# A change to a kernel

A Trainium2 kernel in Tile. Each change is traced through the code before it is run; then its result is given, and at the end why.

## The inputs

From the reference program:

~~~python
kernel_name = 'mk_gnn_ffn_d4_gnn_r16_cf23c2'
~~~

The reference program's inputs, by name, type and shape:

~~~text
x: float32 [625, 512]
src: int32 [10000]
dst: int32 [10000]
edge_weight: float32 [10000]
L0_gnn_W: float32 [512, 512]
L0_gnn_b: float32 [512]
L0_ffn_ln1_g: float32 [512]
L0_ffn_ln1_b: float32 [512]
L0_ffn_Wq: float32 [512, 512]
L0_ffn_bq: float32 [512]
L0_ffn_Wk: float32 [512, 512]
L0_ffn_bk: float32 [512]
L0_ffn_Wv: float32 [512, 512]
L0_ffn_bv: float32 [512]
L0_ffn_Wo: float32 [512, 512]
L0_ffn_bo: float32 [512]
L0_ffn_gate_W: float32 [512, 8]
L0_ffn_gate_b: float32 [8]
L0_ffn_W1: float32 [8, 512, 2048]
L0_ffn_b1: float32 [8, 2048]
L0_ffn_W2: float32 [8, 2048, 512]
L0_ffn_b2: float32 [8, 512]
L1_gnn_W: float32 [512, 512]
L1_gnn_b: float32 [512]
L1_ffn_ln_g: float32 [512]
L1_ffn_ln_b: float32 [512]
L1_ffn_wg_group: float32 [512, 4]
L1_ffn_wg_inner: float32 [4, 512, 8]
L1_ffn_W1: float32 [4, 8, 512, 128]
L1_ffn_b1: float32 [4, 8, 128]
L1_ffn_W2: float32 [4, 8, 128, 512]
L1_ffn_b2: float32 [4, 8, 512]
L1_ffn_gln_g: float32 [4, 512]
L1_ffn_gln_b: float32 [4, 512]
L2_gnn_gate_W: float32 [512, 4]
L2_gnn_gate_b: float32 [4]
L2_gnn_Wl: float32 [4, 2, 512, 512]
L2_gnn_bl: float32 [4, 2, 512]
L2_gnn_Wr: float32 [4, 2, 512, 512]
L2_ffn_W_ih: float32 [4, 2048, 512]
L2_ffn_W_hh: float32 [4, 2048, 512]
L2_ffn_b_ih: float32 [4, 2048]
L2_ffn_b_hh: float32 [4, 2048]
L2_ffn_W_sel: float32 [4, 1536]
L2_ffn_b_sel: float32 [4]
L3_gnn_W1: float32 [512, 1024]
L3_gnn_b1: float32 [1024]
L3_gnn_W2: float32 [1024, 512]
L3_gnn_b2: float32 [512]
L3_ffn_pos_w: float32 [512, 1, 3]
L3_ffn_pos_b: float32 [512]
L3_ffn_qkv_w: float32 [1536, 512]
L3_ffn_qkv_b: float32 [1536]
L3_ffn_wo_w: float32 [512, 512]
L3_ffn_wo_b: float32 [512]
~~~

## The kernel

This version passes the check below. Parts that the changes do not touch are left out, as marked.

~~~python
from contextlib import ExitStack
import concourse.bass as bass
import concourse.tile as tile
from concourse import mybir
from concourse.bass import ds
from concourse._compat import with_exitstack
F32 = mybir.dt.float32
I32 = mybir.dt.int32
U32 = mybir.dt.uint32
AF = mybir.ActivationFunctionType
ALU = mybir.AluOpType
AX = mybir.AxisListType
ET = mybir.EngineType
PSUM = bass.MemoryType.PSUM
DRAM = bass.MemoryType.DRAM
N, D, P, NT = 625, 512, 125, 5
KC = D // 128
HALVES = ((0, 313), (313, 312))
EDGES = 10000
EC = EDGES // P
EPS = 1e-5
NEG = -3.0e38
FAR = -1.0e30
HEADS = 8
STEPS = 25
BLOCKS = N // STEPS
class Ctx:
    def __init__(self, tc, ins, out, stack):
        self.tc, self.nc, self.ins, self.out = tc, tc.nc, ins, out
        nc = tc.nc
        pool = lambda name, bufs, **k: stack.enter_context(tc.tile_pool(name=name, bufs=bufs, **k))
# ... lines 32 to 34 left out
        self.dram = pool("scratch", 1, space=DRAM)
        self.iota = self.keep.tile([128, N], F32, name="iota")
        nc.gpsimd.iota(self.iota, pattern=[[1, N]], base=0, channel_multiplier=0,
                       allow_small_or_imprecise_dtypes=True)
        part = self.keep.tile([128, 1], F32, name="part")
        nc.gpsimd.iota(part, pattern=[[0, 1]], base=0, channel_multiplier=1,
                       allow_small_or_imprecise_dtypes=True)
        self.ident = self.keep.tile([128, 128], F32, name="ident")
        nc.vector.tensor_scalar(self.ident, self.iota[:, :128], part, None, op0=ALU.is_equal)
        self.ones = self.keep.tile([128, 128], F32, name="ones")
        nc.vector.memset(self.ones, 1.0)
        self.x = self.keep.tile([P, NT, D], F32, name="x")
        nc.sync.dma_start(self.x, ins["x"].rearrange("(t p) d -> p t d", p=P))
        self.graph = {
            k: self.dram.tile([P, NT, N], F32, name=f"graph_{k}") for k in ("weighted", "mean", "sym")
        }
    def weight(self, src, a):
        t = self.weights.tile([128, 2048], F32, name="w")
        v = t.rearrange("p (a b) -> p a b", a=a)
        self.nc.sync.dma_start(v, src)
        return v
    def row_bcast(self, pool, src, n, name, bufs=None):
        t = pool.tile([128, n], F32, name=name, **({"bufs": bufs} if bufs else {}))
        self.nc.scalar.dma_start(t, bass.AP(tensor=src.tensor, offset=src.offset, ap=[[0, 128], [1, n]]))
        return t
    def columns(self, pool, ps, src, n, name):
        rows = self.small.tile([128, 128], F32, name="rows")
        self.nc.scalar.dma_start(rows[:n], src)
        return self.flip(pool, ps, rows, n, name)
    def flip(self, pool, ps, rows, n, name):
        pt = ps.tile([128, 512], F32, name="pt")
        self.nc.tensor.transpose(pt[:, :n], rows[:n], self.ident[:n, :n])
        t = pool.tile([128, n], F32, name=name)
        self.nc.vector.tensor_copy(t, pt[:, :n])
        return t
    def rsqrt(self, out, v, shape):
        nc = self.nc
        s = self.small.tile(shape, F32, name="rs_s", tag=f"rs_s{shape[-1]}")
        nc.scalar.activation(s, v, AF.Sqrt)
        nc.vector.reciprocal(out, s)
        nc.vector.tensor_mul(s, out, out)
        nc.vector.tensor_mul(s, s, v)
        nc.vector.tensor_scalar(s, s, -0.5, 1.5, op0=ALU.mult, op1=ALU.add)
        nc.vector.tensor_mul(out, out, s)
    def layernorm(self, dst, src, g=None, b=None):
        nc = self.nc
        st = self.small.tile([P, NT, 6], F32, name="ln_st")
        mv = self.small.tile([P, NT, 2], F32, name="ln_mv")
# ... lines 83 to 85 left out
        v = self.small.tile([P, NT], F32, name="ln_v")
        nc.vector.tensor_scalar_add(v, mv[:, :, 1], EPS)
        r = self.small.tile([P, NT], F32, name="ln_r")
# ... lines 89 to 95 left out
    def feature_major(self, ps, dst, src):
        nc = self.nc
        for t in range(NT):
            pt = ps.tile([128, 512], F32, name="pt")
            for k in range(KC):
                nc.tensor.transpose(pt[:, k * P:(k + 1) * P], src[:, t, k * 128:(k + 1) * 128],
                                    self.ident[:P, :P])
            self.copy(t, dst[:, :, t * P:(t + 1) * P], pt[:, :KC * P].rearrange("p (k n) -> p k n", k=KC))
    def copy(self, turn, dst, src):
        if turn % 2:
            self.nc.scalar.copy(dst, src)
        else:
            self.nc.vector.tensor_copy(dst, src)
    def top8(self, values, n, pool):
        nc = self.nc
        mx = pool.tile([P, n, 8], F32, name="top_v")
        at = pool.tile([P, n, 8], U32, name="top_i")
        for i in range(n):
            nc.vector.max(mx[:, i], values[:, i])
            nc.vector.max_index(at[:, i], mx[:, i], values[:, i])
        atf = pool.tile([P, n, 8], F32, name="top_f")
        nc.vector.tensor_copy(atf, at)
        return mx, atf
    def one_hot(self, out, atf, i, weight, n):
        nc = self.nc
        cols = self.iota[:P, None, :8].to_broadcast([P, n, 8])
        nc.vector.tensor_tensor(out, cols, atf[:, :, i:i + 1].to_broadcast([P, n, 8]), ALU.is_equal)
        nc.vector.tensor_tensor(out, out, weight.to_broadcast([P, n, 8]), ALU.mult)
    def load_graph(self, pool, kind):
        m = pool.tile([P, NT, N], F32, name=f"m_{kind}")
        self.nc.sync.dma_start(m, self.graph[kind])
        return m
    def aggregate(self, out, m, t, h, start=True, stop=True):
        for s in range(NT):
            self.nc.tensor.matmul(out, m[:, s, t * P:(t + 1) * P], h[:, s, :],
                                  start=start and s == 0, stop=stop and s == NT - 1)
    def aggregate_T(self, ps, dst, m, h):
        for f in range(KC):
            for i, (n0, w) in enumerate(HALVES):
                pa = ps.tile([128, 512], F32, name="pa")
                for s in range(NT):
                    self.nc.tensor.matmul(pa[:, :w], h[:, s, f * 128:(f + 1) * 128], m[:, s, n0:n0 + w],
                                          start=s == 0, stop=s == NT - 1)
                self.copy(i, dst[:, f, n0:n0 + w], pa[:, :w])
    def linear(self, out, xT, t, w, start=True, stop=True):
        k_n = w.shape[1]
        for k in range(k_n):
            self.nc.tensor.matmul(out, xT[:, k, t * P:(t + 1) * P], w[:, k, :],
                                  start=start and k == 0, stop=stop and k == k_n - 1)
    def linear_T(self, out, xT, n0, w, wt, c, start=True, stop=True):
        k_n = wt.shape[1]
        for k in range(k_n):
            self.nc.tensor.matmul(out, wt[:, k, c * 128:(c + 1) * 128], xT[:, k, n0:n0 + w],
                                  start=start and k == 0, stop=stop and k == k_n - 1)
    def attention(self, qT, kT, v, oT, scale, topk):
        nc, tc = self.nc, self.tc
        with ExitStack() as st:
            E = st.enter_context
            work = E(tc.tile_pool(name="att", bufs=2))
            stat = E(tc.tile_pool(name="att_stat", bufs=4))
            ps_s = E(tc.tile_pool(name="att_ps_s", bufs=2, space=PSUM))
            ps_t = E(tc.tile_pool(name="att_ps_t", bufs=1, space=PSUM))
            ps_o = E(tc.tile_pool(name="att_ps_o", bufs=2, space=PSUM))
            for h in range(HEADS):
                c, r = h // 2, (h % 2) * 64
                pT = work.tile([P, NT, N], F32, name="pT")
                for t in range(NT):
                    s = ps_s.tile([P, 1024], F32, name="s")
# ... lines 164 to 166 left out
                    m8 = stat.tile([P, 8], F32, name="m8")
                    nc.vector.max(m8, s[:, :N])
                    nm = stat.tile([P, 1], F32, name="nm")
                    nc.vector.tensor_scalar_mul(nm, m8[:, 0:1], -scale)
                    p = work.tile([P, N], F32, name="p")
                    tot = stat.tile([P, 1], F32, name="tot")
                    if topk:
                        nc.scalar.activation(p, s[:, :N], AF.Exp, bias=nm, scale=scale)
                        rest = work.tile([P, N], F32, name="rest")
                        nc.vector.match_replace(rest, m8, s[:, :N], NEG)
                        n8 = stat.tile([P, 8], F32, name="n8")
# ... lines 178 to 183 left out
                    rt = stat.tile([P, 1], F32, name="rt")
                    nc.vector.reciprocal(rt, tot)
                    nc.gpsimd.tensor_scalar(p, p, rt, None, op0=ALU.mult)
                    pt = ps_t.tile([P, 2, 512], F32, name="ptr")
# ... lines 188 to 193 left out
                for i, (n0, w) in enumerate(HALVES):
                    o = ps_o.tile([128, 512], F32, name="o")
# ... lines 196 to 199 left out
def graph_and_L0_gnn(C):
    nc, tc, I = C.nc, C.tc, C.ins
    with ExitStack() as st:
        E = st.enter_context
        pool = E(tc.tile_pool(name="g", bufs=1))
        hot = E(tc.tile_pool(name="g_hot", bufs=3))
        src = pool.tile([P, 2, EC], I32, name="edge_i")
        nc.sync.dma_start(src[:, 0], I["src"].rearrange("(p c) -> p c", p=P))
        nc.sync.dma_start(src[:, 1], I["dst"].rearrange("(p c) -> p c", p=P))
        ew = pool.tile([P, EC], F32, name="edge_w")
        nc.sync.dma_start(ew, I["edge_weight"].rearrange("(p c) -> p c", p=P))
        ef = pool.tile([P, 2, EC], F32, name="edge_f")
        nc.vector.tensor_copy(ef, src)
        count = pool.tile([P, NT, N], F32, name="count")
        weighted = pool.tile([P, NT, N], F32, name="weighted")
        with tc.tile_pool(name="g_ps", bufs=1, space=PSUM) as ps:
            for n0, w in ((0, 209), (209, 208), (417, 208)):
                acc = [ps.tile([P, 2, w], F32, name=f"edge_ps{t}", tag=f"edge_ps{t}") for t in range(NT)]
                for c in range(EC):
                    hs = hot.tile([P, N], F32, name="hot_src")
                    nc.vector.tensor_scalar(hs, C.iota[:P], ef[:, 0, c:c + 1], None, op0=ALU.is_equal)
                    hd = hot.tile([P, 2, w], F32, name="hot_dst", tag="hot_dst")
# ... lines 222 to 231 left out
        with tc.tile_pool(name="g_ps2", bufs=2, space=PSUM) as ps:
            dcol = pool.tile([P, NT], F32, name="dcol")
            nc.vector.reduce_sum(dcol, count, axis=AX.X)
            nc.vector.tensor_scalar_add(dcol, dcol, 1.0)
            scol = pool.tile([P, NT], F32, name="scol")
            C.rsqrt(scol, dcol, [P, NT])
            drow = pool.tile([P, N], F32, name="drow")
            for n0, w in HALVES:
                pr = ps.tile([128, 512], F32, name="pt")
# ... lines 241 to 244 left out
            inv = pool.tile([P, N], F32, name="inv")
            nc.vector.tensor_scalar_max(inv, drow, 1.0)
            nc.vector.reciprocal(inv, inv)
            m = pool.tile([P, NT, N], F32, name="m")
            nc.vector.tensor_mul(m, count, inv[:, None, :].to_broadcast([P, NT, N]))
            nc.sync.dma_start(C.graph["mean"], m)
            def symmetric(m, col, row):
                sq = C.small.tile([P, NT], F32, name="sq")
                nc.vector.tensor_mul(sq, col, col)
                for t in range(NT):
                    nc.vector.scalar_tensor_tensor(m[:, t], count[:, t], col[:, t:t + 1], row,
                                                   op0=ALU.mult, op1=ALU.mult)
                    diag = m[:, t, t * P:(t + 1) * P]
                    nc.vector.scalar_tensor_tensor(diag, C.ident[:P, :P], sq[:, t:t + 1], diag,
                                                   op0=ALU.mult, op1=ALU.add)
            nc.vector.tensor_scalar_add(drow, drow, 1.0)
            trow = pool.tile([P, N], F32, name="trow")
            C.rsqrt(trow, drow, [P, N])
            tcol = pool.tile([P, NT], F32, name="tcol")
            for t in range(NT):
                junk = C.small.tile([P, P], F32, name="junk")
                nc.vector.scalar_tensor_tensor(junk, C.ident[:P, :P], 1.0, trow[:, t * P:(t + 1) * P],
                                               op0=ALU.mult, op1=ALU.mult, accum_out=tcol[:, t:t + 1])
            sym = pool.tile([P, NT, N], F32, name="weighted")
            symmetric(sym, tcol, trow)
            nc.sync.dma_start(C.graph["sym"], sym)
            srow = pool.tile([P, N], F32, name="srow")
            for t in range(NT):
                dg = C.small.tile([P, P], F32, name="junk")
                nc.vector.tensor_scalar(dg, C.ident[:P, :P], scol[:, t:t + 1], None, op0=ALU.mult)
                pr = ps.tile([128, 512], F32, name="pt")
                nc.tensor.matmul(pr[:P, :P], C.ones[:P, :P], dg, start=True, stop=True)
                nc.vector.tensor_copy(srow[:, t * P:(t + 1) * P], pr[:P, :P])
            m0 = pool.tile([P, NT, N], F32, name="m")
            symmetric(m0, scol, srow)
            xn = pool.tile([P, NT, D], F32, name="xn")
            C.layernorm(xn, C.x)
            xT = pool.tile([128, KC, N], F32, name="xT")
# ... lines 283 to 285 left out
            h = pool.tile([P, NT, D], F32, name="h")
            for t in range(NT):
                ph = ps.tile([P, D], F32, name="ph")
                C.linear(ph, xT, t, w)
                nc.vector.tensor_add(h[:, t], ph, bias[:P])
            for t in range(NT):
                po = ps.tile([P, D], F32, name="ph")
                C.aggregate(po, m0, t, h)
                nc.vector.scalar_tensor_tensor(C.x[:, t], po, 0.0, C.x[:, t], op0=ALU.max, op1=ALU.add)
def L0_ffn(C):
    nc, tc, I = C.nc, C.tc, C.ins
    E8, FF = 8, 2048
    W = lambda name: I["L0_ffn_" + name]
    with ExitStack() as st:
        E = st.enter_context
        pool = E(tc.tile_pool(name="a", bufs=1))
        xn = pool.tile([P, NT, D], F32, name="xn")
        C.layernorm(xn, C.x)
        t_tok = pool.tile([P, NT, D], F32, name="t_tok")
        with ExitStack() as st2:
            apool = st2.enter_context(tc.tile_pool(name="aa", bufs=1))
            oT = apool.tile([128, KC, N], F32, name="oT")
            qT = apool.tile([128, KC, N], F32, name="qT")
            kT = apool.tile([128, KC, N], F32, name="kT")
            v = apool.tile([P, NT, D], F32, name="v")
            with tc.tile_pool(name="a_ps", bufs=2, space=PSUM) as ps:
                xT = apool.tile([128, KC, N], F32, name="xT")
                C.feature_major(ps, xT, xn)
                for dst, w, b in ((qT, "Wq", "bq"), (kT, "Wk", "bk")):
                    wt = C.weight(W(w).rearrange("(k p) n -> p k n", p=128), KC)
                    col = C.columns(pool, ps, W(b).rearrange("(c p) -> c p", p=128), KC, "col_" + b)
                    for c in range(KC):
                        for n0, n in HALVES:
                            pq = ps.tile([128, 512], F32, name="pq")
# ... lines 320 to 324 left out
                for t in range(NT):
                    pv = ps.tile([P, D], F32, name="pv")
# ... lines 327 to 329 left out
            with tc.tile_pool(name="a_ps2", bufs=2, space=PSUM) as ps:
                wt = C.weight(W("Wo").rearrange("(k p) n -> p k n", p=128), KC)
                bo = C.row_bcast(pool, W("bo"), D, "bias", 2)
                for t in range(NT):
                    po = ps.tile([P, D], F32, name="po")
# ... lines 335 to 340 left out
        tT = pool.tile([128, KC, N], F32, name="tT")
        sel = pool.tile([P, NT, E8], F32, name="sel")
        out = pool.tile([P, NT, D], F32, name="xn")
        with tc.tile_pool(name="a_ps3", bufs=2, space=PSUM) as ps:
            C.feature_major(ps, tT, t_tok)
            gw = pool.tile([128, KC, E8], F32, name="gw")
            nc.scalar.dma_start(gw, W("gate_W").rearrange("(k p) e -> p k e", p=128))
            gb = C.row_bcast(pool, W("gate_b"), E8, "gb")
            pg = ps.tile([P, NT, E8], F32, name="pg")
            for t in range(NT):
                C.linear(pg[:, t], tT, t, gw)
            pr = pool.tile([P, NT, E8], F32, name="probs")
            nc.vector.tensor_tensor(pr, pg, gb[:P, None, :].to_broadcast([P, NT, E8]), ALU.add)
            mx = pool.tile([P, NT], F32, name="gmax")
# ... lines 355 to 362 left out
            selT = pool.tile([E8, NT, P], F32, name="selT")
            b2 = pool.tile([E8, D], F32, name="b2")
            nc.scalar.dma_start(b2, W("b2"))
            for t in range(NT):
                pt = ps.tile([128, 512], F32, name="pt")
                nc.tensor.transpose(pt[:E8, :P], sel[:, t], C.ident[:P, :P])
                nc.vector.tensor_copy(selT[:, t], pt[:E8, :P])
                po = ps.tile([P, D], F32, name="po")
# ... lines 371 to 373 left out
        with ExitStack() as st2:
            E2 = st2.enter_context
            hid_pool = E2(tc.tile_pool(name="a_hid", bufs=3))
            ps_h = E2(tc.tile_pool(name="a_ps_h", bufs=3, space=PSUM))
            ps_o = E2(tc.tile_pool(name="a_ps_o", bufs=1, space=PSUM))
            for e in range(E8):
                acc = [ps_o.tile([P, D], F32, name=f"eo{t}") for t in range(NT)]
                for q in range(4):
                    w1 = C.weight(W("W1")[e, :, q * 512:(q + 1) * 512].rearrange("(k p) n -> p k n", p=128), KC)
                    w2 = C.weight(W("W2")[e, q * 512:(q + 1) * 512, :].rearrange("(k p) n -> p k n", p=128), KC)
                    for c in range(4):
                        f = q * 4 + c
                        hid = hid_pool.tile([128, N], F32, name="hid")
                        for n0, n in HALVES:
                            ph = ps_h.tile([128, 512], F32, name="ph")
# ... lines 389 to 399 left out
def L1_gnn(C):
    nc, tc, I = C.nc, C.tc, C.ins
    with ExitStack() as st:
        E = st.enter_context
        pool = E(tc.tile_pool(name="b", bufs=1))
        ps = E(tc.tile_pool(name="b_ps", bufs=2, space=PSUM))
        m = C.load_graph(pool, "weighted")
        xn = pool.tile([P, NT, D], F32, name="xn")
        C.layernorm(xn, C.x)
        xT = pool.tile([128, KC, N], F32, name="xT")
# ... lines 410 to 412 left out
        h = pool.tile([P, NT, D], F32, name="h")
        for t in range(NT):
            ph = ps.tile([P, D], F32, name="ph")
            C.linear(ph, xT, t, w)
            C.copy(t, h[:, t], ph)
        for t in range(NT):
            po = ps.tile([P, D], F32, name="ph")
            C.aggregate(po, m, t, h)
            y = pool.tile([P, D], F32, name="y", bufs=2)
# ... lines 422 to 424 left out
def L1_ffn(C):
    nc, tc, I = C.nc, C.tc, C.ins
    G, EX, NG = 4, 8, 5
    W = lambda name: I["L1_ffn_" + name]
    with ExitStack() as st:
        E = st.enter_context
        pool = E(tc.tile_pool(name="c", bufs=1))
        xin = pool.tile([P, NT, D], F32, name="xin")
        C.layernorm(xin, C.x)
        z = pool.tile([P, NT, D], F32, name="z")
        C.layernorm(z, xin, C.row_bcast(pool, W("ln_g"), D, "ln_g"), C.row_bcast(pool, W("ln_b"), D, "ln_b"))
        zT = pool.tile([128, KC, N], F32, name="zT")
        lg = pool.tile([P, NT, NG, EX], F32, name="lg")
        nc.vector.memset(lg, FAR)
        with tc.tile_pool(name="c_ps", bufs=2, space=PSUM) as ps:
            xT = pool.tile([128, KC, N], F32, name="xT")
            C.feature_major(ps, xT, xin)
            C.feature_major(ps, zT, z)
            wg = pool.tile([128, KC, G], F32, name="wg")
            nc.scalar.dma_start(wg, W("wg_group").rearrange("(k p) g -> p k g", p=128))
            wi = pool.tile([128, KC, G, EX], F32, name="wi")
            for g in range(G):
                nc.scalar.dma_start(wi[:, :, g], W("wg_inner")[g].rearrange("(k p) e -> p k e", p=128))
            for t in range(NT):
                pg = ps.tile([P, G], F32, name="pg")
                C.linear(pg, xT, t, wg)
                nc.vector.tensor_copy(lg[:, t, G, :G], pg)
                pi = ps.tile([P, G * EX], F32, name="pi")
# ... lines 453 to 457 left out
        s0 = pool.tile([P, n, 1], F32, name="s0")
        s1 = pool.tile([P, n, 1], F32, name="s1")
# ... lines 460 to 464 left out
        gate = pool.tile([P, n, EX], F32, name="gate")
        second = pool.tile([P, n, EX], F32, name="second")
# ... lines 467 to 469 left out
        out = pool.tile([P, NT, D], F32, name="xT")
        moe = pool.tile([P, NT, D], F32, name="moe")
        y = pool.tile([P, NT, D], F32, name="y")
        rows = E(tc.tile_pool(name="c_rows", bufs=2))
        hid_pool = E(tc.tile_pool(name="c_hid", bufs=3))
        ps_h = E(tc.tile_pool(name="c_ps_h", bufs=3, space=PSUM))
        ps_o = E(tc.tile_pool(name="c_ps_o", bufs=3, space=PSUM))
        ps_t = E(tc.tile_pool(name="c_ps_t", bufs=1, space=PSUM))
        for g in range(G):
            b2 = rows.tile([EX, D], F32, name="b2")
# ... lines 480 to 482 left out
            for t in range(NT):
                pt = ps_t.tile([EX, P], F32, name="ptg")
                nc.tensor.transpose(pt, gate[:, t * NG + g], C.ident[:P, :P])
                gT = rows.tile([EX, P], F32, name="gT")
                nc.vector.tensor_copy(gT, pt)
                po = ps_o.tile([P, D], F32, name="po")
                nc.tensor.matmul(po, gT, b2, start=True, stop=True)
                nc.vector.tensor_add(moe[:, t], po, z[:, t])
            for e4 in range(EX // 4):
                w1 = C.weights.tile([128, 4, KC, 128], F32, name="w")
# ... lines 493 to 495 left out
                for e in range(4):
                    ex = e4 * 4 + e
                    hid = hid_pool.tile([128, N], F32, name="hid")
                    for n0, w in HALVES:
                        ph = ps_h.tile([128, 512], F32, name="ph")
# ... lines 501 to 503 left out
                    for t in range(NT):
                        po = ps_o.tile([P, D], F32, name="po")
# ... lines 506 to 518 left out
def L2_gnn(C):
    nc, tc, I = C.nc, C.tc, C.ins
    EX = 4
    W = lambda name: I["L2_gnn_" + name]
    with ExitStack() as st:
        E = st.enter_context
        pool = E(tc.tile_pool(name="d", bufs=1))
        m = C.load_graph(pool, "mean")
        xn = pool.tile([P, NT, D], F32, name="xn")
        C.layernorm(xn, C.x)
        xT = pool.tile([128, KC, N], F32, name="xT")
        aT = pool.tile([128, KC, N], F32, name="aT")
        with tc.tile_pool(name="d_ps", bufs=2, space=PSUM) as ps:
            C.feature_major(ps, xT, xn)
            gw = pool.tile([128, KC, EX], F32, name="gw")
            nc.scalar.dma_start(gw, W("gate_W").rearrange("(k p) e -> p k e", p=128))
            gb = C.row_bcast(pool, W("gate_b"), EX, "gb")
            pg = ps.tile([P, NT, EX], F32, name="pg")
            for t in range(NT):
                C.linear(pg[:, t], xT, t, gw)
            pr = pool.tile([P, NT, 8], F32, name="probs")
            nc.vector.memset(pr, -1.0)
            p4 = pool.tile([P, NT, EX], F32, name="p4")
            nc.vector.tensor_tensor(p4, pg, gb[:P, None, :].to_broadcast([P, NT, EX]), ALU.add)
            mx = pool.tile([P, NT], F32, name="gmax")
# ... lines 544 to 550 left out
            gate = pool.tile([P, NT, 8], F32, name="gate")
            second = pool.tile([P, NT, 8], F32, name="second")
# ... lines 553 to 557 left out
        work = E(tc.tile_pool(name="d_work", bufs=2))
        ps_h = E(tc.tile_pool(name="d_ps_h", bufs=3, space=PSUM))
        ps_o = E(tc.tile_pool(name="d_ps_o", bufs=4, space=PSUM))
        for e in range(EX):
            wl, wr = (C.weight(W(n)[e, 0].rearrange("(k p) n -> p k n", p=128), KC) for n in ("Wl", "Wr"))
            hT = work.tile([128, KC, N], F32, name="hT")
            for c in range(KC):
                for n0, w in HALVES:
                    ph = ps_h.tile([128, 512], F32, name="ph")
# ... lines 567 to 572 left out
            hw = work.tile([P, NT, D], F32, name="hw")
            for t in range(NT):
                po = ps_o.tile([P, D], F32, name="po")
                C.linear(po, hT, t, wl)
                C.copy(t, hw[:, t], po)
            for t in range(NT):
                po = ps_o.tile([P, D], F32, name="po")
                C.linear(po, hT, t, wr, stop=False)
                C.aggregate(po, m, t, hw, start=False)
                y = work.tile([P, D], F32, name="y")
# ... lines 583 to 585 left out
def L2_ffn(C):
    nc, tc, I = C.nc, C.tc, C.ins
    S = 4
    W = lambda name: I["L2_ffn_" + name]
    ORDER = (1, 0, 2, 3)
    gx = C.dram.tile([BLOCKS, S, 4, 128, STEPS * 4], F32, name="gx")
    xs = C.dram.tile([BLOCKS, STEPS * 8], F32, name="xs")
    with ExitStack() as st:
        E = st.enter_context
        pool = E(tc.tile_pool(name="e", bufs=1))
        whh = pool.tile([128, S, KC, 4 * D], F32, name="whh")
# ... lines 597 to 602 left out
        wx = pool.tile([128, KC, 8], F32, name="wx")
        nc.scalar.dma_start(wx, W("WselT")[:, 8:12])
        wsel = pool.tile([128, 2, 4, 8], F32, name="wsel")
# ... lines 606 to 609 left out
        with ExitStack() as st2:
            E2 = st2.enter_context
            p2 = E2(tc.tile_pool(name="e_in", bufs=1))
            ps = E2(tc.tile_pool(name="e_ps", bufs=2, space=PSUM))
            xT = p2.tile([128, KC, N], F32, name="xT")
            xn = p2.tile([P, NT, D], F32, name="xn", tag="gates", bufs=2)
            C.layernorm(xn, C.x)
            C.feature_major(ps, xT, xn)
            b = p2.tile([16, 2, D], F32, name="b")
# ... lines 619 to 621 left out
            pt = ps.tile([128, 512], F32, name="pt")
            for s in range(4):
                nc.tensor.transpose(pt[:, s * 16:s * 16 + 16], b[:, 0, s::4], C.ident[:16, :16])
            bias = p2.tile([128, 64], F32, name="bias")
            nc.vector.tensor_copy(bias, pt[:, :64])
            sel = p2.tile([P, NT, 8], F32, name="sel")
            bsel = p2.tile([128, 8], F32, name="bsel")
# ... lines 629 to 631 left out
            for t in range(NT):
                pt = ps.tile([128, 512], F32, name="pt")
# ... lines 634 to 637 left out
            nc.scalar.dma_start(xs.rearrange("b (u e) -> (b u) e", e=8).rearrange("(t p) e -> p t e", p=P), sel)
            for e in range(S):
                for g, q in enumerate(ORDER):
                    w = C.weight(W("WihT")[e, :, q * 512:(q + 1) * 512].rearrange("(k p) n -> p k n", p=128), KC)
                    gt = p2.tile([128, N, 4], F32, name="gt", tag="gates", bufs=2)
                    for s in range(4):
                        for i, (n0, n) in enumerate(HALVES):
                            pg = ps.tile([128, 512], F32, name="pg", bufs=4)
# ... lines 646 to 656 left out
        with ExitStack() as st2:
            E2 = st2.enter_context
            state = E2(tc.tile_pool(name="e_state", bufs=1))
            hist = state.tile([128, N, KC], F32, name="hist")
            with tc.tile_pool(name="e_ps2", bufs=1, space=PSUM) as ps:
                recurrence(C, state, ps, whh, wsel, gx, xs, hist)
            with tc.tile_pool(name="e_ps3", bufs=2, space=PSUM) as ps:
                for t in range(NT):
                    pt = ps.tile([P, D], F32, name="pt")
                    for s in range(KC):
                        nc.tensor.transpose(pt[:, s * 128:(s + 1) * 128], hist[:, t * P:(t + 1) * P, s], C.ident)
                    xv = C.x[:, t].rearrange("p (u s) -> p s u", s=4)
                    nc.vector.tensor_add(xv, xv, pt.rearrange("p (s u) -> p s u", s=4))
def recurrence(C, pool, ps, whh, wsel, gx, xs, hist):
    nc, tc = C.nc, C.tc
    S = 4
    t_ = lambda shape, name, dtype=F32: pool.tile(shape, dtype, name=name)
    gxb = [t_([128, S * 4, STEPS, 4], f"gxb{i}") for i in range(2)]
    xsb = [t_([1, STEPS * 8], f"xsb{i}") for i in range(2)]
    zero = t_([128, KC], "zero")
    col = t_([128, 4, 4, 32], "col")
    ga = t_([128, 4, 4], "ga")
    sg = t_([128, 3, 4], "sg")
    cg = t_([128, 2, 4], "cg")
    prod = t_([128, 2, 4], "prod")
    th = t_([128, 4], "th")
    mx, ix = t_([1, 8], "mx"), t_([1, 8], "ix", U32)
    pa = ps.tile([128, 512], F32, name="pa")
    lg = [ps.tile([1, 8], F32, name=f"lg{i}") for i in range(2)]
    nc.vector.memset(zero, 0.0)
    nc.vector.memset(cg, 0.0)
    nc.vector.memset(pa, 0.0)
    one = C.ones[0:1, 0:1]
    names = "a ga g c th h lg ix ta pr mx".split()
    sem = {k: nc.alloc_semaphore(f"lstm_{k}") for k in names}
    loaded = [nc.alloc_semaphore(f"lstm_dma{i}") for i in range(2)]
    with tc.tile_critical():
        with nc.Block() as block:
            @block.sync
            def _(sync):
                for b in range(BLOCKS):
                    if b >= 2:
                        sync.wait_ge(sem["h"], (b - 1) * STEPS)
                    sync.dma_start(gxb[b % 2].rearrange("p a u c -> p a (u c)"),
                                   gx[b].rearrange("s q p f -> p (s q) f")).then_inc(loaded[b % 2], 16)
                    sync.dma_start(xsb[b % 2], xs[b:b + 1]).then_inc(loaded[b % 2], 16)
            @block.tensor
            def _(pe):
                for t in range(N):
                    b, u = divmod(t, STEPS)
                    if u == 0:
                        pe.wait_ge(loaded[b % 2], 32 * (b // 2 + 1))
                    h = hist[:, t - 1] if t else zero
                    l = lg[t % 2]
                    pe.matmul(l, one, xsb[b % 2][:, u * 8:u * 8 + 8], start=True, stop=False)
                    if t:
                        pe.wait_ge(sem["c"], t)
                    for s in range(KC):
                        pe.matmul(l, cg[:, 0, s:s + 1], wsel[:, 1, s], start=False, stop=False)
                    if t:
                        pe.wait_ge(sem["h"], t)
                    for s in range(KC):
                        m = pe.matmul(l, h[:, s:s + 1], wsel[:, 0, s], start=False, stop=s == KC - 1)
                    m.then_inc(sem["lg"])
                    pe.wait_ge(sem["ix"], t + 1)
                    cell = nc.values_load(ix[0:1, 0:1], engines=(ET.PE,), min_val=0, max_val=S - 1,
                                          skip_runtime_bounds_check_because="the argmax of four")
                    def gates(e):
                        for s in range(KC):
                            for j in range(4):
                                m = pe.matmul(pa[32 * j:32 * j + 1], h[:, s:s + 1],
                                              whh[:, e, s, j * 512:j * 512 + 512],
                                              start=s == 0, stop=s == KC - 1)
                        m.then_inc(sem["a"])
                    with pe.If(cell < 2):
                        with pe.If(cell < 1):
                            gates(0)
                        with pe.Else():
                            gates(1)
                    with pe.Else():
                        with pe.If(cell < 3):
                            gates(2)
                        with pe.Else():
                            gates(3)
            @block.scalar
            def _(act):
                for t in range(N):
                    act.wait_ge(sem["ga"], t + 1)
                    act.activation(sg, ga[:, 0:3], AF.Sigmoid)
                    act.activation(cg[:, 1], ga[:, 3], AF.Tanh).then_inc(sem["g"])
                    act.wait_ge(sem["c"], t + 1)
                    act.activation(th, cg[:, 0], AF.Tanh).then_inc(sem["th"])
            @block.vector
            def _(dve):
                for t in range(N):
                    b, u = divmod(t, STEPS)
                    if u == 0:
                        dve.wait_ge(loaded[b % 2], 32 * (b // 2 + 1))
                    gxs = gxb[b % 2].rearrange("p (e g) u c -> p e g u c", e=S)
                    dve.wait_ge(sem["lg"], t + 1)
                    dve.max(mx, lg[t % 2]).then_inc(sem["mx"])
                    dve.wait_ge(sem["mx"], t + 1)
                    dve.max_index(ix, mx, lg[t % 2]).then_inc(sem["ix"])
                    dve.wait_ge(sem["ix"], t + 1)
                    cell = nc.values_load(ix[0:1, 0:1], engines=(ET.DVE,), min_val=0, max_val=S - 1,
                                          skip_runtime_bounds_check_because="the argmax of four")
                    dve.wait_ge(sem["a"], t + 1)
                    dve.transpose(col, pa.rearrange("p (g r s) -> p g s r", g=4, s=4)).then_inc(sem["ta"])
                    dve.wait_ge(sem["ta"], t + 1)
                    dve.tensor_tensor(ga, col[:, :, :, 0],
                                      gxs[:, ds(cell, 1), :, u, :].rearrange("p a g c -> p (a g) c"),
                                      ALU.add).then_inc(sem["ga"])
                    dve.wait_ge(sem["g"], t + 1)
                    dve.tensor_tensor(prod, sg[:, 0:2], cg, ALU.mult).then_inc(sem["pr"])
                    dve.wait_ge(sem["pr"], t + 1)
                    dve.tensor_tensor(cg[:, 0], prod[:, 0], prod[:, 1], ALU.add).then_inc(sem["c"])
                    dve.wait_ge(sem["th"], t + 1)
                    dve.tensor_tensor(hist[:, t], th, sg[:, 2], ALU.mult).then_inc(sem["h"])
        nc.gpsimd.drain()
        for k in list(sem.values()) + loaded:
            nc.gpsimd.sem_clear(k)
def L3_gnn(C):
    nc, tc, I = C.nc, C.tc, C.ins
    W = lambda name: I["L3_gnn_" + name]
    K2 = 8
    with ExitStack() as st:
        E = st.enter_context
        pool = E(tc.tile_pool(name="f", bufs=1))
        ps = E(tc.tile_pool(name="f_ps", bufs=2, space=PSUM))
        m = C.load_graph(pool, "sym")
        xn = pool.tile([P, NT, D], F32, name="xn")
        C.layernorm(xn, C.x)
        aT = pool.tile([128, KC, N], F32, name="aT")
        C.aggregate_T(ps, aT, m, xn)
        b1 = C.columns(pool, ps, W("b1").rearrange("(c p) -> c p", p=128), K2, "b1")
        b2 = C.row_bcast(pool, W("b2"), D, "b2")
        hT = pool.tile([128, K2, N], F32, name="hT")
        for j in range(2):
            w1 = C.weight(W("W1")[:, j * 512:(j + 1) * 512].rearrange("(k p) n -> p k n", p=128), KC)
            for c in range(4):
                for n0, w in HALVES:
                    ph = ps.tile([128, 512], F32, name="pa")
                    C.linear_T(ph[:, :w], aT, n0, w, w1, c)
                    nc.scalar.activation(hT[:, j * 4 + c, n0:n0 + w], ph[:, :w], AF.Relu,
                                         bias=b1[:, j * 4 + c:j * 4 + c + 1])
        w2 = [C.weight(W("W2")[j * 512:(j + 1) * 512, :].rearrange("(k p) n -> p k n", p=128), KC) for j in range(2)]
        hw = pool.tile([P, NT, D], F32, name="hw")
        for t in range(NT):
            po = ps.tile([P, D], F32, name="po")
            C.linear(po, hT[:, 0:4], t, w2[0], stop=False)
            C.linear(po, hT[:, 4:8], t, w2[1], start=False)
            C.copy(t, hw[:, t], po)
        for t in range(NT):
            po = ps.tile([P, D], F32, name="po")
            C.aggregate(po, m, t, hw)
            y = pool.tile([P, D], F32, name="y", bufs=2)
            nc.vector.tensor_add(y, po, b2[:P])
            nc.vector.scalar_tensor_tensor(C.x[:, t], y, 0.0, C.x[:, t], op0=ALU.max, op1=ALU.add)
def L3_ffn(C):
    nc, tc, I = C.nc, C.tc, C.ins
    W = lambda name: I["L3_ffn_" + name]
    with ExitStack() as st:
        E = st.enter_context
        pool = E(tc.tile_pool(name="h", bufs=1))
        qT = pool.tile([128, KC, N], F32, name="qT")
        kT = pool.tile([128, KC, N], F32, name="kT")
        v = pool.tile([P, NT, D], F32, name="v")
        oT = pool.tile([128, KC, N], F32, name="oT")
        with tc.tile_pool(name="h_ps", bufs=2, space=PSUM) as ps:
            xn = pool.tile([P, NT, D], F32, name="xn")
            C.layernorm(xn, C.x)
            xT = pool.tile([128, KC, N], F32, name="xT")
            C.feature_major(ps, xT, xn)
            pw = pool.tile([128, KC, 3], F32, name="pw")
            nc.scalar.dma_start(pw, W("pos_w").rearrange("(k p) c -> p k c", p=128))
            pb = C.columns(pool, ps, W("pos_b").rearrange("(k p) -> k p", p=128), KC, "pb")
            yT = pool.tile([128, KC, N], F32, name="yT")
# ... lines 834 to 842 left out
            for j, dst in enumerate((qT, kT)):
                w = C.weight(W("qkv_wT")[:, j * 512:(j + 1) * 512].rearrange("(k p) n -> p k n", p=128), KC)
                for c in range(KC):
                    for n0, n in HALVES:
                        pq = ps.tile([128, 512], F32, name="pq")
# ... lines 848 to 852 left out
            for t in range(NT):
                pv = ps.tile([P, D], F32, name="pv")
# ... lines 855 to 857 left out
        with tc.tile_pool(name="h_ps2", bufs=2, space=PSUM) as ps:
            w = C.weight(W("wo_wT").rearrange("(k p) n -> p k n", p=128), KC)
            bo = C.row_bcast(pool, W("wo_b"), D, "bo")
            for t in range(NT):
                po = ps.tile([P, D], F32, name="po")
# ... lines 863 to 865 left out
PHASES = [graph_and_L0_gnn, L0_ffn, L1_gnn, L1_ffn, L2_gnn, L2_ffn, L3_gnn, L3_ffn]
@with_exitstack
def kernel_body(ctx: ExitStack, tc: tile.TileContext, ins, out: bass.AP):
    C = Ctx(tc, ins, out, ctx)
    for phase in PHASES:
        phase(C)
    rows = out.rearrange("(t p) d -> t p d", p=P)
    for t in range(NT):
        tc.nc.sync.dma_start(rows[t], C.x[:, t])
# ... lines 875 to 878 left out
    def gates(name):
        v = a.pop(name)
        v = v.reshape(4, 4, D, *v.shape[2:])
        return np.stack([v[:, 0], v[:, 1], v[:, 3], v[:, 2]], axis=1).reshape(4, 4 * D, *v.shape[3:])
# ... lines 883 to 894 left out
def kernel(**inputs):
# ... lines 896 to 899 left out
    for name, a in laid_out(inputs).items():
        arrays[f"in_{name}_dram"] = a
        ins[name] = nc.dram_tensor(f"in_{name}_dram", a.shape, mybir.dt.from_np(a.dtype), kind="ExternalInput").ap()
    out = nc.dram_tensor("out_0_dram", (N, D), F32, kind="ExternalOutput").ap()
# ... lines 904 to 908 left out
~~~

## The check

Each version is built for the chip and then run in the instruction-level simulator with its race detector on. The run must end, and the outputs must be finite and agree with the reference within bounds. A version can fail by a data race, a semaphore race, a deadlock, NaN or inf, wrong values, a read of memory that it has not written, or a refusal by the build. The simulator fills memory that was never written with NaN and refuses most reads of bytes that still belong to an earlier tile. Tile gives a tile its slot at its first write; tiles of one tag take their slots in the order in which the code first writes them, while other ready work may be reordered; a deadlock over slots is found when the kernel is built.

## Change 1, to the kernel above

~~~diff
--- before.py
+++ after.py
@@ -587,9 +587,9 @@
     nc, tc, I = C.nc, C.tc, C.ins
     S = 4
     W = lambda name: I["L2_ffn_" + name]
-    ORDER = (1, 0, 2, 3)
+    ORDER = (1, 0, 3, 2)
     gx = C.dram.tile([BLOCKS, S, 4, 128, STEPS * 4], F32, name="gx")
-    xs = C.dram.tile([BLOCKS, STEPS * 8], F32, name="xs")
+    xs = C.dram.tile([1, N * 8 + 8], F32, name="xs")
     with ExitStack() as st:
         E = st.enter_context
         pool = E(tc.tile_pool(name="e", bufs=1))
@@ -635,7 +635,8 @@
                 nc.vector.tensor_add(sel[:, t], pt[:P, :8], bsel[:P])
             nc.vector.memset(sel[0:1, 0, 0:1], 0.0)
             nc.vector.memset(sel[0:1, 0, 1:8], FAR)
-            nc.scalar.dma_start(xs.rearrange("b (u e) -> (b u) e", e=8).rearrange("(t p) e -> p t e", p=P), sel)
+            nc.scalar.dma_start(xs[0, :N * 8].rearrange("(t p e) -> p t e", p=P, e=8), sel)
+            nc.scalar.dma_start(xs[:, N * 8:], sel[0:1, 0])
             for e in range(S):
                 for g, q in enumerate(ORDER):
                     w = C.weight(W("WihT")[e, :, q * 512:(q + 1) * 512].rearrange("(k p) n -> p k n", p=128), KC)
@@ -657,14 +658,14 @@
         with ExitStack() as st2:
             E2 = st2.enter_context
             state = E2(tc.tile_pool(name="e_state", bufs=1))
-            hist = state.tile([128, N, KC], F32, name="hist")
+            hist = state.tile([128, N + 1, KC], F32, name="hist")
             with tc.tile_pool(name="e_ps2", bufs=1, space=PSUM) as ps:
                 recurrence(C, state, ps, whh, wsel, gx, xs, hist)
             with tc.tile_pool(name="e_ps3", bufs=2, space=PSUM) as ps:
                 for t in range(NT):
                     pt = ps.tile([P, D], F32, name="pt")
                     for s in range(KC):
-                        nc.tensor.transpose(pt[:, s * 128:(s + 1) * 128], hist[:, t * P:(t + 1) * P, s], C.ident)
+                        nc.tensor.transpose(pt[:, s * 128:(s + 1) * 128], hist[:, 1 + t * P:1 + (t + 1) * P, s], C.ident)
                     xv = C.x[:, t].rearrange("p (u s) -> p s u", s=4)
                     nc.vector.tensor_add(xv, xv, pt.rearrange("p (s u) -> p s u", s=4))
 def recurrence(C, pool, ps, whh, wsel, gx, xs, hist):
@@ -672,62 +673,69 @@
     S = 4
     t_ = lambda shape, name, dtype=F32: pool.tile(shape, dtype, name=name)
     gxb = [t_([128, S * 4, STEPS, 4], f"gxb{i}") for i in range(2)]
-    xsb = [t_([1, STEPS * 8], f"xsb{i}") for i in range(2)]
-    zero = t_([128, KC], "zero")
-    col = t_([128, 4, 4, 32], "col")
-    ga = t_([128, 4, 4], "ga")
-    sg = t_([128, 3, 4], "sg")
+    xsb = [t_([1, STEPS * 8 + 8], f"xsb{i}") for i in range(2)]
+    xrow = t_([1, 8], "xrow")
+    hT = t_([128, KC], "hT")
+    col_a, col_o = t_([128, 3, 4, 32], "col_a"), t_([128, 4, 32], "col_o")
+    ga, go = t_([128, 3, 4], "ga"), t_([128, 4], "go")
+    sfi, so = t_([128, 2, 4], "sfi"), t_([128, 4], "so")
     cg = t_([128, 2, 4], "cg")
     prod = t_([128, 2, 4], "prod")
     th = t_([128, 4], "th")
     mx, ix = t_([1, 8], "mx"), t_([1, 8], "ix", U32)
-    pa = ps.tile([128, 512], F32, name="pa")
-    lg = [ps.tile([1, 8], F32, name=f"lg{i}") for i in range(2)]
-    nc.vector.memset(zero, 0.0)
+    pa = ps.tile([128, 384], F32, name="pa")
+    po = ps.tile([128, 128], F32, name="po")
+    lg = ps.tile([1, 8], F32, name="lg")
+    nc.vector.memset(hT, 0.0)
     nc.vector.memset(cg, 0.0)
     nc.vector.memset(pa, 0.0)
+    nc.vector.memset(po, 0.0)
     one = C.ones[0:1, 0:1]
-    names = "a ga g c th h lg ix ta pr mx".split()
+    names = "x lg mx ix st a ta ga fig o to ao pr c th h".split()
     sem = {k: nc.alloc_semaphore(f"lstm_{k}") for k in names}
+    nums = [getattr(v, "num", v) for v in sem.values()]
+    assert nums == list(range(nums[0], nums[0] + len(nums))), nums
+    every = range(nums[0], nums[0] + len(nums))
     loaded = [nc.alloc_semaphore(f"lstm_dma{i}") for i in range(2)]
+    free = [nc.alloc_semaphore(f"lstm_free{i}") for i in range(2)]
     with tc.tile_critical():
         with nc.Block() as block:
             @block.sync
             def _(sync):
                 for b in range(BLOCKS):
                     if b >= 2:
-                        sync.wait_ge(sem["h"], (b - 1) * STEPS)
+                        sync.wait_ge(free[b % 2], b // 2)
                     sync.dma_start(gxb[b % 2].rearrange("p a u c -> p a (u c)"),
                                    gx[b].rearrange("s q p f -> p (s q) f")).then_inc(loaded[b % 2], 16)
-                    sync.dma_start(xsb[b % 2], xs[b:b + 1]).then_inc(loaded[b % 2], 16)
+                    sync.dma_start(xsb[b % 2], xs[0:1, b * STEPS * 8:(b + 1) * STEPS * 8 + 8]
+                                   ).then_inc(loaded[b % 2], 16)
             @block.tensor
             def _(pe):
-                for t in range(N):
-                    b, u = divmod(t, STEPS)
-                    if u == 0:
-                        pe.wait_ge(loaded[b % 2], 32 * (b // 2 + 1))
-                    h = hist[:, t - 1] if t else zero
-                    l = lg[t % 2]
-                    pe.matmul(l, one, xsb[b % 2][:, u * 8:u * 8 + 8], start=True, stop=False)
-                    if t:
-                        pe.wait_ge(sem["c"], t)
+                with pe.Fori(0, N):
+                    pe.wait_ge(sem["x"], 1)
+                    pe.matmul(lg, one, xrow, start=True, stop=False)
+                    pe.wait_ge(sem["c"], 1)
                     for s in range(KC):
-                        pe.matmul(l, cg[:, 0, s:s + 1], wsel[:, 1, s], start=False, stop=False)
-                    if t:
-                        pe.wait_ge(sem["h"], t)
+                        pe.matmul(lg, cg[:, 0, s:s + 1], wsel[:, 1, s], start=False, stop=False)
+                    pe.wait_ge(sem["h"], 1)
                     for s in range(KC):
-                        m = pe.matmul(l, h[:, s:s + 1], wsel[:, 0, s], start=False, stop=s == KC - 1)
+                        m = pe.matmul(lg, hT[:, s:s + 1], wsel[:, 0, s], start=False, stop=s == KC - 1)
                     m.then_inc(sem["lg"])
-                    pe.wait_ge(sem["ix"], t + 1)
+                    pe.wait_ge(sem["ix"], 1)
                     cell = nc.values_load(ix[0:1, 0:1], engines=(ET.PE,), min_val=0, max_val=S - 1,
                                           skip_runtime_bounds_check_because="the argmax of four")
                     def gates(e):
-                        for s in range(KC):
-                            for j in range(4):
-                                m = pe.matmul(pa[32 * j:32 * j + 1], h[:, s:s + 1],
-                                              whh[:, e, s, j * 512:j * 512 + 512],
-                                              start=s == 0, stop=s == KC - 1)
-                        m.then_inc(sem["a"])
+                        for out, c0, n, name in ((pa, 0, 384, "a"), (po, 384, 128, "o")):
+                            for s in range(KC):
+                                for j in range(4):
+                                    m = pe.matmul(out[32 * j:32 * j + 1], hT[:, s:s + 1],
+                                                  whh[:, e, s, j * 512 + c0:j * 512 + c0 + n],
+                                                  start=s == 0, stop=s == KC - 1)
+                                    if name == "a" and s == 1 and j == 0:
+                                        m.then_inc(sem["st"])
+                                if name == "a" and s == 0:
+                                    pe.sem_clear(every)
+                            m.then_inc(sem[name])
                     with pe.If(cell < 2):
                         with pe.If(cell < 1):
                             gates(0)
@@ -740,40 +748,58 @@
                             gates(3)
             @block.scalar
             def _(act):
-                for t in range(N):
-                    act.wait_ge(sem["ga"], t + 1)
-                    act.activation(sg, ga[:, 0:3], AF.Sigmoid)
-                    act.activation(cg[:, 1], ga[:, 3], AF.Tanh).then_inc(sem["g"])
-                    act.wait_ge(sem["c"], t + 1)
+                with act.Fori(0, N):
+                    act.wait_ge(sem["ga"], 1)
+                    act.activation(sfi, ga[:, 0:2], AF.Sigmoid)
+                    act.activation(cg[:, 1], ga[:, 2], AF.Tanh).then_inc(sem["fig"])
+                    act.wait_ge(sem["ao"], 1)
+                    act.activation(so, go, AF.Sigmoid)
+                    act.wait_ge(sem["c"], 1)
                     act.activation(th, cg[:, 0], AF.Tanh).then_inc(sem["th"])
             @block.vector
             def _(dve):
-                for t in range(N):
-                    b, u = divmod(t, STEPS)
-                    if u == 0:
-                        dve.wait_ge(loaded[b % 2], 32 * (b // 2 + 1))
+                wait = lambda k: dve.wait_ge(sem[k], 1)
+                for b in range(BLOCKS):
+                    dve.wait_ge(loaded[b % 2], 32 * (b // 2 + 1))
                     gxs = gxb[b % 2].rearrange("p (e g) u c -> p e g u c", e=S)
-                    dve.wait_ge(sem["lg"], t + 1)
-                    dve.max(mx, lg[t % 2]).then_inc(sem["mx"])
-                    dve.wait_ge(sem["mx"], t + 1)
-                    dve.max_index(ix, mx, lg[t % 2]).then_inc(sem["ix"])
-                    dve.wait_ge(sem["ix"], t + 1)
-                    cell = nc.values_load(ix[0:1, 0:1], engines=(ET.DVE,), min_val=0, max_val=S - 1,
-                                          skip_runtime_bounds_check_because="the argmax of four")
-                    dve.wait_ge(sem["a"], t + 1)
-                    dve.transpose(col, pa.rearrange("p (g r s) -> p g s r", g=4, s=4)).then_inc(sem["ta"])
-                    dve.wait_ge(sem["ta"], t + 1)
-                    dve.tensor_tensor(ga, col[:, :, :, 0],
-                                      gxs[:, ds(cell, 1), :, u, :].rearrange("p a g c -> p (a g) c"),
-                                      ALU.add).then_inc(sem["ga"])
-                    dve.wait_ge(sem["g"], t + 1)
-                    dve.tensor_tensor(prod, sg[:, 0:2], cg, ALU.mult).then_inc(sem["pr"])
-                    dve.wait_ge(sem["pr"], t + 1)
-                    dve.tensor_tensor(cg[:, 0], prod[:, 0], prod[:, 1], ALU.add).then_inc(sem["c"])
-                    dve.wait_ge(sem["th"], t + 1)
-                    dve.tensor_tensor(hist[:, t], th, sg[:, 2], ALU.mult).then_inc(sem["h"])
+                    if b == 0:
+                        dve.tensor_copy(xrow, xsb[0][:, 0:8]).then_inc(sem["x"])
+                        dve.memset(cg, 0.0).then_inc(sem["c"])
+                        dve.memset(hT, 0.0).then_inc(sem["h"])
+                    with dve.Fori(0, STEPS) as u:
+                        wait("lg")
+                        dve.max(mx, lg).then_inc(sem["mx"])
+                        wait("mx")
+                        dve.max_index(ix, mx, lg).then_inc(sem["ix"])
+                        wait("st")
+                        cell = nc.values_load(ix[0:1, 0:1], engines=(ET.DVE,), min_val=0, max_val=S - 1,
+                                              skip_runtime_bounds_check_because="the argmax of four")
+                        dve.tensor_copy(xrow, xsb[b % 2][:, ds(u * 8 + 8, 8)]).then_inc(sem["x"])
+                        dve.tensor_copy(hist[:, ds(u + b * STEPS, 1)].rearrange("p a k -> p (a k)"), hT)
+                        wait("a")
+                        dve.transpose(col_a, pa.rearrange("p (g r s) -> p g s r", g=3, s=4)).then_inc(sem["ta"])
+                        wait("ta")
+                        dve.tensor_tensor(ga, col_a[:, :, :, 0],
+                                          gxs[:, ds(cell, 1), 0:3, ds(u, 1), :].rearrange("p a g u c -> p (a g) (u c)"),
+                                          ALU.add).then_inc(sem["ga"])
+                        wait("o")
+                        dve.transpose(col_o, po.rearrange("p (r s) -> p s r", s=4)).then_inc(sem["to"])
+                        wait("fig")
+                        dve.tensor_tensor(prod, sfi, cg, ALU.mult).then_inc(sem["pr"])
+                        wait("to")
+                        dve.tensor_tensor(go, col_o[:, :, 0],
+                                          gxs[:, ds(cell, 1), 3, ds(u, 1), :].rearrange("p a u c -> p (a u c)"),
+                                          ALU.add).then_inc(sem["ao"])
+                        wait("pr")
+                        dve.tensor_tensor(cg[:, 0], prod[:, 0], prod[:, 1], ALU.add).then_inc(sem["c"])
+                        wait("th")
+                        dve.tensor_tensor(hT, th, so, ALU.mult).then_inc(sem["h"])
+                    if b < BLOCKS - 2:
+                        dve.drain().then_inc(free[b % 2])
+                dve.wait_ge(sem["h"], 1)
+                dve.tensor_copy(hist[:, N], hT)
         nc.gpsimd.drain()
-        for k in list(sem.values()) + loaded:
+        for k in list(sem.values()) + loaded + free:
             nc.gpsimd.sem_clear(k)
 def L3_gnn(C):
     nc, tc, I = C.nc, C.tc, C.ins
~~~

### Trace

1. Hunks in order.
- `ORDER` becomes (1, 0, 3, 2); `xs` becomes one flat row of `N * 8 + 8` = 5008 floats.
- `sel` is stored to `xs[0, :N * 8]`, and a second DMA fills the 8-float tail from `sel[0:1, 0]`.
- `hist` grows to N + 1 rows; the final transposes read from row `1 + t * P`.
- Buffers: `xsb` gains 8 columns; `xrow`, `hT`, `col_a`, `col_o`, `go`, `sfi`, `so` are new and `ga` shrinks to [128, 3, 4]; PSUM holds `pa` [128, 384], `po` [128, 128] and one `lg`.
- Semaphores: 16 names gathered in the range `every`; `free[0..1]` are new and outside it, as is `loaded`.
- Sync waits on `free[b % 2]`. PE and ACT become `Fori(0, N)`, DVE becomes 25 blocks of `Fori(0, STEPS)`. Every per-step wait is `>= 1`, and PE runs `pe.sem_clear(every)` once a step.

2. Are `xs` and `xsb` in bounds and written? Block 0 reads `xs[0:208]`, block 12 reads 2400:2608, block 24 reads 4800:5008, which ends at the size. The tail 5000:5008 is written by the second DMA. In `ds(u * 8 + 8, 8)`, u = 0 gives 8:16 and u = 24 gives 200:208, inside `STEPS * 8 + 8` = 208. Step t + 1 thus gets row t + 1 of `sel`.

3. Does the `hist` shift hold? At global step t the copy writes `hT`, still the state from step t − 1, to row `u + b * STEPS` = t. Row 0 gets zeros, row 624 gets the state of step 623, and `dve.tensor_copy(hist[:, N], hT)` writes row 625. The reader covers rows 1 to 125 at t = 0 and 501 to 625 at t = 4, all written.

4. Gate order. `pa` takes columns 0:384 of each 512-wide group, `po` takes 384:512. `ga[:, 2]` now goes to Tanh and `go` to Sigmoid, so slots 2 and 3 swap roles, which matches the swap in `ORDER` for `gx`. The layout of `whh` must swap likewise, but its load (lines 597 to 602) and part of `laid_out` are left out, so no finding on values is drawn.

5. PSUM and operands. `pa` is 1536 bytes a partition, `po` 512 and `lg` 32: three live tiles, three banks. Each matmul writes partition `32 * j` with `start=s == 0`, so each quadrant's group opens its own region. DVE transposes `pa` after `wait("a")` while PE writes `po` in another bank. PE reopens `lg` at step t + 1 with only `pe.wait_ge(sem["x"], 1)`. That `x` comes from a copy behind `wait("st")`, and `st` follows PE's wait on `ix`, so `max_index` has finished reading `lg`.

6. Block hand-over. DVE raises `free[b % 2]` from a drain for b = 0 to 22. Sync at b = 2 needs `free[0] >= 1` (block 0), at b = 13 `free[1] >= 6` (blocks 1, 3, 5, 7, 9, 11), at b = 24 `free[0] >= 12` (blocks 0 to 22, even). The counts agree. `loaded` gains 32 a block and is awaited at `32 * (b // 2 + 1)` only by DVE, now the sole reader of `gxb` and `xsb`.

7. Step 0, PE and DVE, with values. The priming sets x = c = h = 1. PE passes its three waits and lg becomes 1; DVE raises mx = 1 and ix = 1 and stops at `wait("st")`. PE issues the four s = 0 matmuls, clears all 16, and the matmul at s = 1, j = 0 raises st = 1. DVE then raises x = 1 after the clear, so it survives into step 1. Next come a, o, ta, ga, to, fig, pr, ao, c, th, h, each to 1.

8. Step 1, DVE: what do its waits see? Nothing is cleared until PE's next clear. `lg` and `mx` were cleared after use and are 0, so `wait("lg")` and `wait("mx")` block properly. `st` was raised after the clear of step 0 and still reads 1. After `dve.max_index(ix, mx, lg).then_inc(sem["ix"])`, `wait("st")` at step 1 can be met by the increment of step 0. The proper increment needs the completion of `max_index`, PE's wait, a register load, two branches, four matmuls and the clear. The removed `dve.wait_ge(sem["ix"], t + 1)` was the line that guarded `nc.values_load(ix...)`; with a stale `st` nothing replaces it. This also reopens step 5 for t ≥ 1.

9. What follows on DVE at step 1? The copy into `xrow` raises x from 1 to 2, unordered with the clear. `wait("a")`, `wait("ta")`, `wait("o")`, `wait("fig")`, `wait("to")`, `wait("pr")` and `wait("th")` all still hold 1 from step 0 until the clear lands. Each is a wait that two increments can meet, racing a clear from another engine. If the clear wipes the new x, PE later stalls at `pe.wait_ge(sem["x"], 1)`; that is a later consequence.

10. ACT, step 0. `act.wait_ge(sem["ga"], 1)` and `act.wait_ge(sem["ao"], 1)` see zeros until DVE raises them after the clear. For `act.wait_ge(sem["c"], 1)`: c was primed to 1, cleared by PE, and the clear precedes st, which precedes ao. ACT therefore reaches this wait after the clear and blocks until the sum into `cg[:, 0]`. Trip 0 is ordered.

11. ACT, step 1. After issuing the Tanh into `th`, ACT loops to `act.wait_ge(sem["ga"], 1)`. `ga` still reads 1. The clear of step 1 requires h of step 0, which requires `th` from that very activation, followed by the `lg` matmuls and the argmax. No line holds ACT back: it has no wait on `st` or on any semaphore that is 0 at this point. So the waits on `ga`, `ao` and `c` pass on the increments of step 0, and ACT repeats trips on old data until a clear stops it, raising `fig` and `th` past 1. The repeated `act.activation(cg[:, 1], ga[:, 2], AF.Tanh)` then writes `cg` with nothing ordering it against DVE's read at step 1, and the repeated write of `so` is unordered with `dve.tensor_tensor(hT, th, so, ALU.mult)`. ACT also spends its 625 trips early, which would starve DVE of `fig` near the end.

12. Build. The range form of `sem_clear`, `Fori` on single engines and the assert on consecutive numbers depend on the builder; the Trainium skill does not say how these are handled, and the verdict does not rest on them.

13. Weighing. Bounds, the PSUM bank count and the block hand-over close. The reset scheme does not: semaphores raised after the clear of step t stay at 1 until the clear of step t + 1, and both ACT and DVE test them in that window. First met is ACT's second `act.wait_ge(sem["ga"], 1)`, satisfied by the increment of step 0 and unordered with the next clear, on every schedule. The unordered accesses to `so`, `cg` and `ix` come one or more instructions after such a wait and rank second; a hang from lost increments or exhausted trips ranks third. The forecast is a semaphore race.

Verdict before the run: it fails with a semaphore race (chance of passing: 4 in 100).

### Result

The version failed with a data race.

~~~text
RaceCondition: Single-core race (core 0)
WRITE(so_10495) without proper synchronization with prior op READ(so_10495) which is DVE instruction #1796, but this WRITE is only synchronized with DVE instructions through #1795.
Prior Instruction I-10805 : DVE TensorTensor wait:S[lstm_th]>=1 out=[dt.float32@hT_10489_set:[[4, 128], [1, 4]]] in=[dt.float32@th_10498_set:[[4, 128], [1, 4]], dt.float32@so_10495_set:[[4, 128], [1, 4]]] op=AluOpType.mult  update:S[lstm_h]++1
Current Instruction I-10766 : ACT Activation wait:S[lstm_ao]>=1 out=[dt.float32@so_10495_set:[[4, 128], [1, 4]]] in=[dt.float32@go_10493_set:[[4, 128], [1, 4]], 0, 1, 0] func=ActivationFunctionType.Sigmoid 
~~~

## Trying a fix

Step 11 found this fault: I-10766, ACT's `so` write behind a stale `lstm_ao`, passes while I-10805, DVE #1796, may still read `so`; ACT is synchronized only through #1795. Step 8 shows the same slip at `st`. Each waiter must consume the entry semaphore it passed.

~~~diff
--- before.py
+++ after.py
@@ -751,4 +751,5 @@
                 with act.Fori(0, N):
                     act.wait_ge(sem["ga"], 1)
+                    act.sem_clear(sem["ga"])
                     act.activation(sfi, ga[:, 0:2], AF.Sigmoid)
                     act.activation(cg[:, 1], ga[:, 2], AF.Tanh).then_inc(sem["fig"])
@@ -773,4 +774,5 @@
                         dve.max_index(ix, mx, lg).then_inc(sem["ix"])
                         wait("st")
+                        dve.sem_clear(sem["st"])
                         cell = nc.values_load(ix[0:1, 0:1], engines=(ET.DVE,), min_val=0, max_val=S - 1,
                                               skip_runtime_bounds_check_because="the argmax of four")
~~~

With `ga` consumed before `th` rises, ACT's next trip must await the addition DVE makes after PE's next clear, so `ao` and `c` are fresh too. With `st` consumed before `h` rises, DVE cannot enter the middle of a step early. Both clears are ordered against PE's clear through `th`, `h` and `st`. Risks: the detector's handling of clears from three engines, a wait fused into a clear, and the left-out `whh` layout. Passing is more likely than not. Chance of passing: 66 in 100.

The patched version passed the check.

The pass bears out the cause at `ga`, which the message points to. The two hunks ran together and neither was tested alone, though the printed code calls for both, and the patched version was not run on a chip. Each clear supplies an order that was missing, so the fault is cured and no part of the change is given up. "Entry semaphore" misnames `st`: a DVE trip enters at `wait("lg")`.

## Why change 1 failed

The rule comes from the message: a write must be synchronized with the prior read of the same bytes by another engine. Counted waits such as `act.wait_ge(sem["ga"], t + 1)` protected the kernel before. For `ga` and `st`: a repeated `>= 1` wait orders only if the count returns to 0 before the next test. The Trainium skill ("Trainium Architecture — The Big Picture") says engines synchronize only through semaphores, so the same overlap is possible on a chip (not run).

The trace in hindsight. Step 11 reached the cause and named the pair of accesses to `so`. Step 13 went wrong in the ranking: "First met is ACT's second `act.wait_ge(sem["ga"], 1)`". It assumed that the checker objects at the stale wait itself. At that moment only one increment of `ga` exists, and the competing clear lies behind `h`, the `lg` matmuls, `max`, `max_index` and four more matmuls. The write of `so` is only the third activation of the trip. Comparing those distances in the printed code would have put the memory conflict first. That the checker raises a semaphore race only once the rival clear or increment arrives is likely, not shown.

Step 11 listed the `cg` write first, but its conflict is with the read of step 1 and comes later. The read of step 0 is covered by `c`. Step 8 says that the stale `st` "also reopens step 5" but leaves out the path. At step 1 `pe.wait_ge(sem["ix"], 1)` is still a real wait, and it orders that trip's read of `lg` by `max_index` before PE reopens `lg`. The order can fail once DVE passes its other old counts and starts the next trip before the clear, where `wait("lg")` passes on the old increment too. The counts in steps 2, 3 and 6 hold.

To carry over. When counted waits become `>= 1` waits with one clear per step, check for each engine that every wait, and first of all the first wait of its next trip, sees 0 until its own increment of that trip, unless another real wait already gives the order it is there for. If one passes on an old increment, walk that engine's next reads and writes against its last real wait, and compare how soon the first uncovered one comes with how soon the rival clear can run.
